# A change to a kernel

A Trainium2 kernel in raw Bass. Each change is traced through the code before it is run; then its result is given, and at the end why.

## The inputs

From the reference program:

~~~python
kernel_name = 'mk_xattn_ffn_d2_seqx_r4_4f4fe9'
~~~

The reference program's inputs, by name, type and shape:

~~~text
x: float32 [16, 256, 256]
ctx_1024: float32 [16, 256, 256]
L0_xattn_Wk: float32 [256, 256]
L0_xattn_Wv: float32 [256, 256]
L0_xattn_bv: float32 [256]
L0_xattn_Wq: float32 [256, 256]
L0_xattn_bq: float32 [256]
L0_xattn_Wo: float32 [256, 256]
L0_xattn_bo: float32 [256]
L0_ffn_ln_g: float32 [256]
L0_ffn_ln_b: float32 [256]
L0_ffn_wq: float32 [256, 256]
L0_ffn_wk: float32 [256, 256]
L0_ffn_wv: float32 [256, 256]
L0_ffn_wo: float32 [256, 256]
L0_ffn_gate_w: float32 [8, 256]
L0_ffn_w1: float32 [8, 256, 1024]
L0_ffn_b1: float32 [8, 1024]
L0_ffn_w2: float32 [8, 1024, 256]
L0_ffn_b2: float32 [8, 256]
L1_xattn_Wq: float32 [256, 256]
L1_xattn_bq: float32 [256]
L1_xattn_Wk: float32 [256, 256]
L1_xattn_bk: float32 [256]
L1_xattn_Wv: float32 [256, 256]
L1_xattn_bv: float32 [256]
L1_ffn_wq: float32 [256, 256]
L1_ffn_bq: float32 [256]
L1_ffn_wk: float32 [256, 256]
L1_ffn_bk: float32 [256]
L1_ffn_wv: float32 [256, 256]
L1_ffn_bv: float32 [256]
L1_ffn_wo: float32 [256, 256]
L1_ffn_bo: float32 [256]
L1_ffn_ln1_g: float32 [256]
L1_ffn_ln1_b: float32 [256]
L1_ffn_ln2_g: float32 [256]
L1_ffn_ln2_b: float32 [256]
L1_ffn_wr: float32 [256, 8]
L1_ffn_w1: float32 [8, 256, 1024]
L1_ffn_b1: float32 [8, 1024]
L1_ffn_w2: float32 [8, 1024, 256]
L1_ffn_b2: float32 [8, 256]
~~~

## The kernel

This version passes the check below. Parts that the changes do not touch are left out, as marked.

~~~python
from contextlib import ExitStack
from itertools import product as product_of
import concourse.bass as bass
from concourse import mybir
F32 = mybir.dt.float32
F32R = mybir.dt.float32r
I32 = mybir.dt.int32
ALU = mybir.AluOpType
ACT = mybir.ActivationFunctionType
AX = mybir.AxisListType.X
P = 128
EPS = 1e-5
SLOT = 32
PARTS = 3
MROW = PARTS * SLOT
C_MASK = {8: 0, 16: 4}
C_SEL, C_HALF, C_EPS, C_FIRST, C_BASE, C_TRI, C_IDENT, C_PAST, C_ID, C_ALL = 8, 12, 16, 20, 28, 36, 164, 292, 296, 328
ROW = 256 + 4
def now(eng, value):
    eng.compute_val(value)
    return value
def wait_first(eng, static, sem, value):
    value = now(eng, value)
    eng.wait_ge(*static)
    eng.wait_ge(sem, value)
class Events:
    def __init__(self, sem, names):
        self.sem, self.names, self.done = sem, names.split(), []
    def start(self, eng):
        eng.sem_inc(self.sem, 1)
    def before(self, rnd):
        return rnd * len(self.names) + 1
    def at(self, rnd, name):
        return rnd * len(self.names) + self.names.index(name) + 2
    def tick(self, name):
        assert self.names[len(self.done) % len(self.names)] == name, (self.names, self.done, name)
        self.done.append(name)
        return self.sem, 1
class Heads:
    def __init__(self, name, width, D, sem):
        self.width = width
        self.nh = SLOT // width
        self.slots = D // SLOT
# ... lines 44 to 57 left out
        self.os = sem(f"{name}_os")
def chain(*threads):
    for thread in threads:
        yield from thread
def steps(thread, n):
    for _ in range(n):
        next(thread)
def weave(main, side, n_main, n_side, tail):
    done = 0
    for i in range(n_main):
        next(main)
        while done < n_side and done * (n_main - tail) < (i + 1) * n_side:
            next(side)
            done += 1
    steps(side, n_side - done)
def idle(n):
    return iter([0] * n)
LIN1, LIN2, POST, HEADS_B, HEADS_D = 12, 18, 5, 26, 13
def schedule(fori, n, lin1, lin2, post, heads_b, heads_d, masks_b, masks_d):
    def round_(r, b=True, p=True, l=True, d=True, ahead=True, last=False):
        nxt = lin1(r + 1) if ahead else iter(())
        side = post(r - 2, last) if p else iter(())
        steps(side, 3 if p else 0)
        if b:
            masks_b(r)
        side = chain(side, lin2(r - 1, ahead) if l else iter(()), (next(nxt) for _ in range(2 * ahead)))
        weave(heads_b(r) if b else iter(()), side, HEADS_B * b, (POST - 3) * p + LIN2 * l + 2 * ahead, TAIL_B)
        steps(nxt, 2 * ahead)
        if d:
            masks_d(r - 1)
        weave(heads_d(r - 1) if d else iter(()), nxt, HEADS_D * d, (LIN1 - 4) * ahead, TAIL_D)
    round_(-1, b=False, p=False, l=False, d=False)
    round_(0, p=False, l=False, d=False)
    round_(1, p=False)
    with fori(2, n - 1) as r:
        round_(r)
    round_(n - 1, ahead=False)
    round_(n, b=False, ahead=False, last=True)
    round_(n + 1, b=False, l=False, d=False, ahead=False, last=True)
TAIL_B, TAIL_D = 5, 3
def layers(nc, a, out, scratch, sem, ident, ones, cst, logits, bank):
    B, S, D = a["x"].shape
    NE, _, FD = a["L0_ffn_w1"].shape
    DC, FC = D // P, FD // P
    assert S == 2 * P and DC == 2 and FC == 8 and B % NE == 0
    x_d = a["x"].rearrange("b (t p) d -> b p t d", p=P)
    ctx_d = a["ctx_1024"].rearrange("b (t p) d -> b p t d", p=P)
    res_d = out[0:B * S, :].rearrange("(b t p) d -> b p t d", p=P, t=2)
    tok_d = scratch["tokens"].rearrange("(b t p) d -> b p t d", p=P, t=2)
    w1_d = a["L0_ffn_w1"].rearrange("e (c p) f -> e p c f", p=P)
    w2_d = a["L0_ffn_w2"].rearrange("e (f p) d -> e p f d", p=P)
    with ExitStack() as stack:
        def sb(name, shape, dt=F32):
            return stack.enter_context(nc.sbuf_tensor(name, shape, dt))
        def tile(name, dt=F32):
            return sb(name, [P, 2, D], dt)
        MA, WA, MC, WvC = tile("MA"), tile("WA"), tile("MC"), tile("WvC")
        wB = {n: tile(f"wB_{n}") for n in ("wq", "wk", "wv", "wo")}
        wD = {n: tile(f"wD_{n}") for n in ("wq", "wk", "wv", "wo")}
        wr = sb("wr", [P, DC, NE])
        cols, b1T = sb("cols", [P, 24]), sb("b1T", [P, B, FC])
        rowA, rowbvC, rowu, rowbvD, rowboD, rowg2, rowb2 = (
# ... lines 120 to 126 left out
        AO = {8: tile("AO0"), 16: tile("AO1")}
        zT, prT, AOTD, H2T, XP, YD = pT, AOT, pT, XFT, XF, X2
        QH, QL, KH, KL = (t[:, :, :].bitcast(F32R) for t in (PR, cT, tile("KH"), AOT))
        diag = sb("diag", [P, 2, P])
        bn, mv = sb("bn", [P, 2, 6]), sb("mv", [P, 2, 2])
        uw, rr = sb("uw", [P, 4]), sb("rr", [P, 4])
        st = sb("st", [P, 20])
        W1, W2, B2 = sb("W1", [P, DC, FD]), sb("W2", [P, FC, D]), sb("B2", [P, 1, D])
        HT = sb("HT", [P, FC, 2 * P])
        KS = HT[:, :, :].rearrange("p (c g) t -> p c g t", c=DC)
        KSs = HT
        QS = {8: sb("QS0", [P, 8, D], F32R), 16: sb("QS1", [P, 8, D], F32R)}
        KM = {8: sb("KM0", [P, 8, 4, D], F32R), 16: sb("KM1", [P, 8, 2, D], F32R)}
        MX, MH, MT = sb("MX", [P, 2, 2, 4]), sb("MH", [P, 2, 2, 4], F32R), sb("MT", [P, 2, 2, P])
        PT = sb("PT", [P, 8, 2, D])
        VA = {w: sb(f"VA{w}", [P, 2, D // w * (w + 1) + SLOT - w - 1]) for w in (8, 16)}
        OS = sb("OS", [P, 8, D])
        rh = sb("rh", [P, 4, 4, 4])
        raw = {n: PT[:, i, :, :] for i, n in enumerate(("WqA", "WkA", "WvA", "WoA", "WqC", "WkC"))}
        vecs, b1rows = OS[0:24, 0, 0:P], OS[:, 1, 0:P]
        def halves(b):
            return bank[b][:, :].rearrange("p (c t) -> p c t", c=2)
        def row(t):
            return t[:, :, :].broadcast_to([P, 2, D])
        COLS = ["L0_xattn_bv", "L0_xattn_bq", "L0_ffn_ln_g", "L0_ffn_ln_b", "L1_xattn_bq", "L1_xattn_bk",
                "L1_ffn_bq", "L1_ffn_bk", "L1_ffn_ln1_g", "L1_ffn_ln1_b",
                "L1_ffn_ln2_g", "L1_ffn_ln2_b"]
        NV = 2 * len(COLS)
        def col(name, c):
            i = 2 * COLS.index(name) + c
            return cols[:, i:i + 1]
        s_load, s_zero, s_cst, s_setpe, s_set = (sem(n) for n in ("s_load", "s_zero", "s_cst", "s_setpe", "s_set"))
        s_x, s_cxA, s_cxC, s_w, s_store = (sem(n) for n in ("s_x", "s_cxA", "s_cxC", "s_w", "s_store"))
        s_stack = {(s, w): sem(f"s_stack_{w}{s}") for s in "BD" for w in "kq"}
        STACKED = 16 * PARTS * 4
        h0, h1 = Heads("h0", 8, D, sem), Heads("h1", 16, D, sem)
        pe = {"A": Events(sem("pe_A"), "nT cxT qT s pT cT o"),
              "B1": Events(sem("pe_B1"), "nT k q v"), "HB": Events(sem("pe_HB"), "os0 os1 os2 os3"),
              "B2": Events(sem("pe_B2"), "aoT wo xfT f0 f1 f2 f3 y"),
              "C": Events(sem("pe_C"), "nT cxT qT self s pT cT o"),
              "D1": Events(sem("pe_D1"), "nT k q v"), "HD": Events(sem("pe_HD"), "os0 os1"),
              "D2": Events(sem("pe_D2"), "aoT wo nT lg")}
        dve = {"A": Events(sem("dve_A"), "bn mv uw n cxT max nb pT rs x"),
               "B1": Events(sem("dve_B1"), "bn mv uw y n kl ql v"), "HB": Events(sem("dve_HB"), "rh0 os0 rh1 os1 rh2 os2 rh3 os3"),
               "B2": Events(sem("dve_B2"), "aoT xf xfT x"),
               "C": Events(sem("dve_C"), "bn mv uw n cxT c0 c max mxs mxc nb z rs diag pT x"),
               "D1": Events(sem("dve_D1"), "bn mv uw y n kl ql v"), "HD": Events(sem("dve_HD"), "rh0 os0 rh1 os1"),
               "D2": Events(sem("dve_D2"), "aoT xp bn mv uw n h2T lg")}
        pool = {"A": Events(sem("pool_A"), "r xb"), "B1": Events(sem("pool_B1"), "r"), "HB": Events(sem("pool_HB"), "x1 y"),
                "B2": Events(sem("pool_B2"), "xb"), "C": Events(sem("pool_C"), "r xb prT"), "D1": Events(sem("pool_D1"), "r yb"),
                "D2": Events(sem("pool_D2"), "r g h2 res")}
        act = {"A": Events(sem("act_A"), "nT qT exp cT"), "B1": Events(sem("act_B1"), "zT kh qh mask0 mask1"),
               "B2": Events(sem("act_B2"), "f0 f1 f2 f3"), "C": Events(sem("act_C"), "nT qT exp pn cT"),
               "D1": Events(sem("act_D1"), "zT kh qh mask0 mask1")}
        def wait(eng, table, part, rnd, name):
            eng.wait_ge(table[part].sem, table[part].at(rnd, name))
        block = stack.enter_context(nc.Block())
        rows = lambda n: a[n].rearrange("(c p) d -> p c d", p=P)
        loads = [(raw[n], rows(f"L0_xattn_{n[:2]}" if n[2] == "A" else f"L1_xattn_{n[:2]}")) for n in raw]
        loads += [(WvC[:, :, :], rows("L1_xattn_Wv"))]
        loads += [(w[n][:, :, :], rows(f"{layer}_ffn_{n}")) for w, layer in ((wB, "L0"), (wD, "L1")) for n in w]
# ... lines 188 to 194 left out
        NLOAD = 16 * len(loads)
        NSET = 11
        @block.sync
        def _(sp):
            def load_x(b):
                sp.dma_start(X0[:, :, :], x_d[b]).then_inc(s_x, 16)
            def load_cx(b, s):
                sp.dma_start(CX[:, :, :], ctx_d[b]).then_inc(s, 16)
            def load_w(b):
                e = now(sp, b % NE)
                sp.dma_start(W1[:, :, :], w1_d[e]).then_inc(s_w, 16)
                sp.dma_start(W2[:, :, :], w2_d[e]).then_inc(s_w, 16)
                sp.dma_start(B2[:, 0, :], a["L0_ffn_b2"][e].partition_broadcast(P)).then_inc(s_w, 16)
            def ready(table, part, rnd, name):
                value = now(sp, table[part].at(rnd, name))
                sp.wait_ge(s_cst, 1)
                sp.wait_ge(table[part].sem, value)
            load_x(0)
            load_cx(0, s_cxA)
            for dst, src in loads:
                sp.dma_start(dst, src).then_inc(s_load, 16)
            load_w(0)
            sp.wait_ge(s_cst, 1)
            slots_d = scratch["slots"].rearrange("(n p r) d -> n p (r d)", p=P, r=4)
            zeros = HT[:, :, :].rearrange("p f t -> p (f t)")
            for i in range(slots_d.shape[0]):
                sp.dma_start(slots_d[i], zeros[:, 0:4 * ROW]).then_inc(s_zero, 16)
            sp.wait_ge(s_zero, 16 * slots_d.shape[0])
            sp.sem_inc(s_store, 16)
            def stacks(part, s, width, b):
                for w, name, parts, heads_, rests_ in (("k", "kl", (0, 0, 1), KH, KL), ("q", "ql", (0, 1, 0), QH, QL)):
                    now(sp, b)
                    ready(dve, part, b, name)
                    dst = KS if w == "k" else QS[width][:, :, :].rearrange("p (c g) t -> p c g t", c=DC)
                    for k, rest in enumerate(parts):
                        for g in range(4):
                            src = (rests_ if rest else heads_)[g * SLOT:(g + 1) * SLOT, :, :].bitcast(F32)
                            sp.dma_start(dst[k * SLOT:(k + 1) * SLOT, :, g, :].bitcast(F32), src).then_inc(s_stack[s, w], 16)
            def lin1(b):
                first = isinstance(b, int) and b == 0
                yield from idle(6)
                if not first:
                    ready(pe, "A", b, "cT")
                    load_cx(now(sp, b - 1), s_cxC)
                else:
                    ready(pe, "A", b, "cT")
                    load_cx(1, s_cxA)
                    ready(dve, "A", b, "n")
                    ready(pool, "A", b, "xb")
                    load_x(1)
                yield
                yield from idle(3)
                stacks("B1", "B", 8, b)
                yield
                yield
            def lin2(b, more):
                yield from idle(6)
                if not (isinstance(b, int) and b == B - 1):
                    nb = now(sp, b + 1)
                    ready(pe, "B2", b, "y")
                    ready(pool, "B2", b, "xb")
                    load_w(nb)
                yield
                yield from idle(5)
                ready(pe, "C", b, "cT")
                if more:
                    nb = now(sp, b + 2)
                    load_cx(nb, s_cxA)
                    load_x(nb)
                elif b == B - 2:
                    load_cx(B - 1, s_cxC)
                yield
                yield from idle(3)
                stacks("D1", "D", 16, b)
                yield
                yield
            def post(b, last):
                yield from idle(2)
                ready(pool, "D2", b, "h2")
                sp.dma_start(tok_d[now(sp, b)], H2[:, :, :]).then_inc(s_store, 16)
                ready(pool, "D2", b, "res")
                sp.dma_start(res_d[now(sp, b)], RES[:, :, :]).then_inc(s_store, 16)
                yield
                yield from idle(2)
            schedule(sp.Fori, B, lin1, lin2, post, lambda b: idle(HEADS_B), lambda b: idle(HEADS_D), lambda b: None, lambda b: None)
            sp.wait_ge(s_store, 16 + B * 32)
        @block.gpsimd
        def _(g):
            def ready(sem_, value):
                wait_first(g, (s_cst, 1), sem_, value)
            g.memset(HT[:, :, :], 0.0).then_inc(s_cst, 1)
            g.memset(MT[:, :, :, :], 0.0)
            for w in VA:
                g.memset(VA[w][:, :, :], 0.0)
                g.memset(QS[w][:, :, :].bitcast(F32), 0.0)
                g.memset(KM[w][:, :, :, :].bitcast(F32), 0.0)
            g.memset(ones[:, :], 1.0).then_inc(s_cst, 1)
            def power(part, b):
                ready(dve[part].sem, dve[part].at(b, "uw"))
                g.tensor_tensor(rr[:, :], uw[:, :], cst[:, C_HALF:C_HALF + 4], ALU.pow).then_inc(*pool[part].tick("r"))
            g.wait_ge(s_load, NLOAD)
            g.wait_ge(s_set, NSET)
            for events in pool.values():
                events.start(g)
            def lin1(b):
                power("A", b)
                yield
                ready(dve["A"].sem, dve["A"].at(b, "n"))
                g.tensor_tensor(XB[:, :, :], X0[:, :, :], row(rowA), ALU.add).then_inc(*pool["A"].tick("xb"))
                yield
                yield from idle(5)
                power("B1", b)
                yield
                yield from idle(4)
            def heads_b(b):
                yield from idle(HEADS_B - 1)
                if not (isinstance(b, int) and b == 0):
                    ready(dve["B2"].sem, dve["B2"].at(b - 1, "x"))
                ready(dve["B1"].sem, dve["B1"].at(b, "n"))
                g.tensor_copy(X1c[:, :, :], X1[:, :, :]).then_inc(*pool["HB"].tick("x1"))
                g.tensor_copy(Yc[:, :, :], Y[:, :, :]).then_inc(*pool["HB"].tick("y"))
                yield
            def lin2(b, more):
                yield from idle(3)
                ready(s_w, b * 48 + 48)
                ready(pool["HB"].sem, pool["HB"].at(b, "x1"))
                ready(pool["D2"].sem, pool["D2"].before(b))
                g.tensor_tensor(XB[:, :, :], X1c[:, :, :], row(B2), ALU.add).then_inc(*pool["B2"].tick("xb"))
                yield
                yield from idle(2)
                power("C", b)
                yield
                ready(dve["C"].sem, dve["C"].at(b, "n"))
                g.tensor_tensor(XB[:, :, :], X2[:, :, :], row(rowbvC), ALU.add).then_inc(*pool["C"].tick("xb"))
                yield
                yield
                ready(act["C"].sem, act["C"].at(b, "qT"))
                g.tensor_tensor(prT[:, :, :], qT[:, :, :], nT[:, :, :], ALU.mult).then_inc(*pool["C"].tick("prT"))
                yield
                yield from idle(3)
                power("D1", b)
                yield
                ready(dve["D1"].sem, dve["D1"].at(b, "y"))
                g.tensor_tensor(YB[:, :, :], YD[:, :, :], row(rowboD), ALU.add).then_inc(*pool["D1"].tick("yb"))
                yield
                yield from idle(3)
            def post(b, last):
                yield
                power("D2", b)
                yield
                ready(s_store, 16 + b * 32)
                ready(dve["D2"].sem, dve["D2"].at(b, "n"))
                g.tensor_tensor(XB[:, :, :], N[:, :, :], row(rowg2), ALU.mult).then_inc(*pool["D2"].tick("g"))
                ready(pool["D2"].sem, pool["D2"].at(b, "g"))
                g.tensor_tensor(H2[:, :, :], XB[:, :, :], row(rowb2), ALU.add).then_inc(*pool["D2"].tick("h2"))
                g.tensor_tensor(RES[:, :, :], X3[:, :, :], XP[:, :, :], ALU.add).then_inc(*pool["D2"].tick("res"))
                yield
                yield from idle(2)
            schedule(g.Fori, B, lin1, lin2, post, heads_b, lambda b: idle(HEADS_D), lambda b: None, lambda b: None)
        @block.tensor
        def _(t):
            mm = t.matmul
            t.wait_ge(s_load, NLOAD)
            t.wait_ge(s_cst, 2)
            def turn(b, src):
                for c in range(2):
                    for r in range(2):
                        i = t.transpose(halves(b)[:, c, r * P:(r + 1) * P], src[:, r, c * P:(c + 1) * P], ident)
                return i
            def product(b, lhsT, rhs, m=2, last=True):
                for o in range(m):
                    for c in range(2):
                        i = mm(halves(b)[:, o, :], lhsT[:, c, o * P:(o + 1) * P], rhs[:, c, :], start=c == 0, stop=last and c == 1)
                return i
# ... lines 369 to 387 left out
                i = mm(bank[2][:, 0:D], col("L0_xattn_bv", c).broadcast_to([P, P]), nT[:, c, :], start=c == 0, stop=c == 1)
            i.then_inc(s_setpe, 1)
            for c in range(2):
                i = mm(bank[3][:, 0:D], col("L1_xattn_bk", c).broadcast_to([P, P]), qT[:, c, :], start=c == 0, stop=c == 1)
            i.then_inc(s_setpe, 1)
            t.wait_ge(s_set, NSET)
            for events in pe.values():
                events.start(t)
            def heads(part, before, s, h, b):
                V, K, Q, per = VA[h.width], KM[h.width], QS[h.width], h.width + 1
                base = {n: now(t, b * v) for n, v in dict(scored=h.slots * h.units, head=h.heads, slot=h.slots, group=h.groups).items()}
                for i, p in product_of(range(h.slots + 3), range(h.pairs)):
                    if (i, p) == (0, 0):
                        wait(t, act, before, b, "mask0")
                        t.wait_ge(s_stack[s, "q"], b * STACKED + STACKED)
                    if (i, p) == (h.slots // 2, 0):
                        wait(t, act, before, b, "mask1")
                    if i < h.slots:
                        for u in range(2 * p, 2 * p + 2):
                            r, pair = divmod(u, h.pairs)
                            n = i * h.units + u
                            if n >= 2:
                                t.wait_ge(h.maxed, base["scored"] + (n - 1))
                            mm(halves(n % 2), Q[0:MROW, i, r * P:(r + 1) * P], K[0:MROW, i, 2 * pair:2 * pair + 2, :], start=True, stop=True).then_inc(h.scored, 1)
                    if 1 <= i <= h.slots and p == 0:
                        t.wait_ge(h.parted, base["slot"] + i)
                        if i >= 2:
                            t.wait_ge(h.rows, base["slot"] + (i - 1))
                        for r in range(2):
                            x = t.transpose(bank[5][:, r * P:(r + 1) * P], MT[:, (i - 1) % 2, r, :], ident)
                        x.then_inc(h.turned, 1)
                    if 2 <= i <= h.slots + 1:
                        slot = i - 2
                        if p == 0:
                            t.wait_ge(h.rows, base["slot"] + (slot + 1))
                        for j in range(2 * p, 2 * p + 2):
# ... lines 424 to 426 left out
                            for kc in range(2):
                                x = mm(halves(2 + n % 2)[:, kc, :], K[:, slot, j, kc * P:(kc + 1) * P], Q[:, slot, :], start=True, stop=True)
                            x.then_inc(h.st, 1)
                    if i >= 3 and p == h.pairs - 1 and (i - 2) * h.nh % 4 == 0:
# ... lines 431 to 453 left out
            def lin1(b):
                yield from idle(2)
                if isinstance(b, int) and b < 2:
                    if b:
                        wait(t, dve, "B1", 0, "v")
                else:
                    wait(t, dve, "D1", b - 2, "v")
                E = pe["A"]
                wait(t, dve, "A", b, "n")
                turn(6, N).then_inc(*E.tick("nT"))
                t.wait_ge(s_cxA, b * 16 + 16)
                turn(7, CX).then_inc(*E.tick("cxT"))
                yield
                wait(t, act, "A", b, "nT")
                product(6, MA, nT).then_inc(*E.tick("qT"))
                yield
                wait(t, act, "A", b, "qT")
                wait(t, dve, "A", b, "cxT")
                product(7, qT, cxT).then_inc(*E.tick("s"))
                yield
                wait(t, act, "A", b, "exp")
                turn(6, PR).then_inc(*E.tick("pT"))
                yield
                wait(t, dve, "A", b, "pT")
                product(7, CX, pT).then_inc(*E.tick("cT"))
                yield
                wait(t, act, "A", b, "cT")
                product(6, cT, WA).then_inc(*E.tick("o"))
                yield
                yield
                E = pe["B1"]
                wait(t, dve, "B1", b, "n")
                turn(7, N).then_inc(*E.tick("nT"))
                yield
                wait(t, act, "B1", b, "zT")
                product(7, wB["wk"], zT).then_inc(*E.tick("k"))
                product(6, wB["wq"], zT).then_inc(*E.tick("q"))
                yield
                wait(t, dve, "B1", b, "ql")
                product(6, zT, wB["wv"]).then_inc(*E.tick("v"))
                yield
            def lin2(b, more):
                E = pe["B2"]
                if isinstance(b, int) and b == 0:
                    wait(t, dve, "B1", 1, "v")
                else:
                    wait(t, dve, "D2", b - 1, "lg")
# ... lines 501 to 510 left out
                for k in range(4):
                    if k >= 2:
                        wait(t, act, "B2", b, f"f{k - 2}")
                    product(7 - k % 2, W1[:, :, 2 * k * P:], XFT).then_inc(*E.tick(f"f{k}"))
                    if k % 2:
                        yield
                wait(t, act, "B2", b, "f3")
                for r in range(2):
                    for f in range(FC):
# ... lines 520 to 525 left out
                E = pe["C"]
# ... lines 527 to 530 left out
                yield
                wait(t, act, "C", b, "nT")
                product(6, MC, nT).then_inc(*E.tick("qT"))
                yield
# ... lines 535 to 541 left out
                yield
                wait(t, act, "C", b, "pn")
                turn(7, PR).then_inc(*E.tick("pT"))
                yield
# ... lines 546 to 552 left out
                yield
                wait(t, act, "C", b, "cT")
                product(7, cT, WvC).then_inc(*E.tick("o"))
                yield
                yield
                E = pe["D1"]
                wait(t, dve, "D1", b, "n")
                turn(6, N).then_inc(*E.tick("nT"))
                yield
                wait(t, act, "D1", b, "zT")
                product(6, wD["wk"], zT).then_inc(*E.tick("k"))
                product(7, wD["wq"], zT).then_inc(*E.tick("q"))
                yield
                wait(t, dve, "D1", b, "ql")
                product(7, zT, wD["wv"]).then_inc(*E.tick("v"))
                yield
            def post(b, last):
                E = pe["D2"]
                if last:
                    wait(t, dve, "D1", b, "v")
                else:
                    wait(t, dve, "B1", b + 2, "v")
                turn(6, AO[16]).then_inc(*E.tick("aoT"))
                yield
                wait(t, dve, "D2", b, "aoT")
                product(7, AOTD, wD["wo"]).then_inc(*E.tick("wo"))
                yield
                yield
                wait(t, dve, "D2", b, "n")
                turn(6, N).then_inc(*E.tick("nT"))
                yield
                wait(t, dve, "D2", b, "h2T")
                for r in range(2):
                    for c in range(2):
                        x = mm(bank[7][:, r * NE:(r + 1) * NE], H2T[:, c, r * P:(r + 1) * P], wr[:, c, :], start=c == 0, stop=c == 1)
                x.then_inc(*E.tick("lg"))
                yield
            schedule(t.Fori, B, lin1, lin2, post, lambda b: heads("HB", "B1", "B", h0, b), lambda b: heads("HD", "D1", "D", h1, b), lambda b: None, lambda b: None)
        @block.vector
        def _(v):
# ... lines 593 to 602 left out
            for n, (dst, b) in enumerate(((nT, 2), (qT, 3), (cxT, 4))):
                v.wait_ge(s_setpe, 2 + n)
                v.tensor_copy(dst[:, :, :], halves(b)).then_inc(s_set, 1)
            for n, (dst, b) in enumerate(((MA, 5), (WA, 6), (MC, 7))):
                v.wait_ge(s_setpe, 5 + n)
                v.tensor_copy(dst[:, :, :], halves(b)).then_inc(s_set, 1)
            v.wait_ge(s_setpe, 8)
            v.tensor_copy(qkbias[:, :], bank[0][:, NV:NV + 4]).then_inc(s_set, 1)
# ... lines 611 to 619 left out
            def moments(part, X, b):
                E = dve[part]
                for r in range(2):
                    x = v.bn_stats(bn[:, r, :], X[:, r, :])
                x.then_inc(*E.tick("bn"))
                wait_first(v, (s_cst, 2), E.sem, E.at(b, "bn"))
                for r in range(2):
                    x = v.bn_aggr(mv[:, r, :], bn[:, r, :])
                x.then_inc(*E.tick("mv"))
                wait(v, dve, part, b, "mv")
                v.tensor_scalar(uw[:, 0:2], mv[:, :, 1], EPS, None, ALU.add)
                v.tensor_scalar(uw[:, 2:4], mv[:, :, 1], 1.0 + EPS, EPS * EPS, ALU.mult, ALU.add).then_inc(*E.tick("uw"))
            def norm(dst, X, k):
                for r in range(2):
                    x = v.tensor_scalar(dst[:, r, :], X[:, r, :], mv[:, r, 0:1], rr[:, k + r:k + r + 1], ALU.subtract, ALU.mult)
                return x
            def take(part, bnk, dst, b, name):
                wait(v, pe, part, b, name)
                v.tensor_copy(dst[:, :, :], halves(bnk)).then_inc(*dve[part].tick(name))
            def rests(part, b, qbank, kbank, bias):
                for n, bnk, head, rest, name in (("k", kbank, KH, KL, "L1_ffn_bk"), ("q", qbank, QH, QL, "L1_ffn_bq")):
                    wait(v, act, part, b, n + "h")
                    if bias:
                        for c in range(2):
                            x = v.scalar_tensor_tensor(rest[:, c, :], halves(bnk)[:, c, :], col(name, c), head[:, c, :].bitcast(F32), ALU.add, ALU.subtract)
                    else:
                        x = v.tensor_tensor(rest, halves(bnk), head.bitcast(F32), ALU.subtract)
                    x.then_inc(*dve[part].tick(n + "l"))
            def values(part, b, w, bnk, bias):
                wait(v, pe, part, b, "v")
                for r in range(2):
                    dst = VA[w][:, r, 0:D // w * (w + 1)].rearrange("p (h d) -> p h d", d=w + 1)[:, :, 0:w]
                    src = halves(bnk)[:, r, :].rearrange("p (h d) -> p h d", d=w)
                    if bias:
                        x = v.tensor_tensor(dst, src, rowbvD[:, 0, :].rearrange("p (h d) -> p h d", d=w), ALU.add)
                    else:
                        x = v.tensor_copy(dst, src)
                x.then_inc(*dve[part].tick("v"))
            def heads(part, h, b):
                E, Q = dve[part], QS[h.width]
# ... lines 660 to 681 left out
                for q in range(h.groups // 2):
                    half, r = divmod(q, 2)
                    ps = bank[q % 2][:, :].rearrange("p (g j d) -> p g j d", g=4, j=4)
                    wait(v, pe, part, b, f"os{q}")
                    v.reciprocal(rh[:, q, :, :], ps[:, :, :, h.width]).then_inc(*E.tick(f"rh{q}"))
                    wait(v, dve, part, b, f"rh{q}")
                    v.tensor_tensor(AO[h.width][:, r, half * per:(half + 1) * per].rearrange("p (g j d) -> p g j d", g=4, j=4), ps[:, :, :, 0:h.width],
                                    rh[:, q, :, :].unsqueeze(3).broadcast_to([P, 4, 4, h.width]), ALU.mult).then_inc(*E.tick(f"os{q}"))
                    yield
            def lin1(b):
                E = dve["A"]
                v.wait_ge(s_x, b * 16 + 16)
                moments("A", X0, b)
                yield
                wait(v, pool, "A", b, "r")
                norm(N, X0, 0).then_inc(*E.tick("n"))
                yield
                take("A", 7, cxT, b, "cxT")
                yield
                yield
                wait(v, pe, "A", b, "s")
                v.tensor_reduce(st[:, 0:2], halves(7), AX, ALU.max).then_inc(*E.tick("max"))
                wait(v, dve, "A", b, "max")
                v.tensor_scalar(st[:, 2:4], st[:, 0:2], -float(D) ** -0.5, None, ALU.mult).then_inc(*E.tick("nb"))
                yield
                take("A", 6, pT, b, "pT")
                v.reciprocal(st[:, 6:8], st[:, 4:6]).then_inc(*E.tick("rs"))
                yield
                yield
                v.wait_ge(pool["HB"].sem, pool["HB"].before(b))
                wait(v, pe, "A", b, "o")
                wait(v, pool, "A", b, "xb")
                wait(v, dve, "A", b, "rs")
                for r in range(2):
                    x = v.scalar_tensor_tensor(X1[:, r, :], halves(6)[:, r, :], st[:, 6 + r:7 + r], XB[:, r, :], ALU.mult, ALU.add)
                x.then_inc(*E.tick("x"))
                wait(v, dve, "A", b, "x")
                moments("B1", X1, b)
                yield
                E = dve["B1"]
                wait(v, pool, "B1", b, "r")
                norm(Y, X1, 0).then_inc(*E.tick("y"))
                norm(N, X1, 2).then_inc(*E.tick("n"))
                yield
                yield
                rests("B1", b, 6, 7, False)
                yield
                values("B1", b, 8, 6, False)
                yield
            def lin2(b, more):
                E = dve["B2"]
# ... lines 733 to 748 left out
                E = dve["C"]
# ... lines 750 to 770 left out
                yield
                wait(v, act, "C", b, "pn")
                v.tensor_tensor(st[:, 14:16], st[:, 4:6], st[:, 8:10], ALU.add).then_inc(*E.tick("z"))
                wait(v, dve, "C", b, "z")
# ... lines 775 to 790 left out
                E = dve["D1"]
                wait(v, pool, "D1", b, "r")
                norm(YD, X3, 0).then_inc(*E.tick("y"))
                norm(N, X3, 2).then_inc(*E.tick("n"))
# ... lines 795 to 800 left out
            def post(b, last):
                E = dve["D2"]
                take("D2", 6, AOTD, b, "aoT")
                yield
                wait(v, pe, "D2", b, "wo")
                wait(v, pool, "D1", b, "yb")
                v.tensor_tensor(XP[:, :, :], halves(7), YB[:, :, :], ALU.add).then_inc(*E.tick("xp"))
                wait(v, dve, "D2", b, "xp")
                moments("D2", XP, b)
                yield
                wait(v, pool, "D2", b, "r")
                norm(N, XP, 0).then_inc(*E.tick("n"))
                yield
                wait(v, pe, "D2", b, "nT")
                for c in range(2):
                    x = v.tensor_scalar(H2T[:, c, :], halves(6)[:, c, :], col("L1_ffn_ln2_g", c), col("L1_ffn_ln2_b", c), ALU.mult, ALU.add)
                x.then_inc(*E.tick("h2T"))
                yield
                wait(v, pe, "D2", b, "lg")
                v.tensor_copy(logits[:, bass.ts(b, 2), :], bank[7][:, 0:2 * NE].rearrange("p (t e) -> p t e", t=2)).then_inc(*E.tick("lg"))
                yield
            schedule(v.Fori, B, lin1, lin2, post, lambda b: heads("HB", h0, b), lambda b: heads("HD", h1, b), lambda b: None, lambda b: None)
        @block.scalar
        def _(s_):
            s_.wait_ge(s_set, NSET)
            for events in act.values():
                events.start(s_)
            def take(part, bnk, dst, b, name, tick=None):
                wait(s_, pe, part, b, name)
                s_.activation(dst[:, :, :], halves(bnk), ACT.Copy).then_inc(*act[part].tick(tick or name))
            def take_cols(part, bnk, dst, b, name, tick, scale=None, bias=None):
                wait(s_, pe, part, b, name)
                for c in range(2):
                    kw = {} if scale is None else {"scale": col(scale, c)}
                    x = s_.activation(dst[:, c, :], halves(bnk)[:, c, :], ACT.Identity, bias=bias(c), **kw)
                x.then_inc(*act[part].tick(tick))
            def masks(part, s, w, b):
                s_.wait_ge(s_stack[s, "k"], b * STACKED + STACKED)
                for half in range(2):
                    for j in range(SLOT // w):
                        x = s_.activation(KM[w][0:MROW, 4 * half:4 * half + 4, j, :], KSs[0:MROW, 4 * half:4 * half + 4, :], ACT.Copy,
                                          scale=cst[0:MROW, C_MASK[w] + j:C_MASK[w] + j + 1])
                    x.then_inc(*act[part].tick(f"mask{half}"))
            def heads(n_steps, h, b):
                base = {n: now(s_, b * k) for n, k in dict(head=h.heads, group=h.groups).items()}
                def outputs(grp):
                    s_.wait_ge(h.pv, base["group"] + (grp + 1))
                    s_.activation(OS[:, grp, :], bank[4][:, 0:D], ACT.Copy).then_inc(h.os, 1)
                for i, p in product_of(range(h.slots + 3), range(h.pairs)):
                    for j in range(2 * p, 2 * p + 2) if 2 <= i <= h.slots + 1 else ():
                        n = (i - 2) * h.nh + j
                        s_.wait_ge(h.st, base["head"] + (n + 1))
                        if n >= 8:
                            s_.wait_ge(h.pv, base["group"] + (n // 4 - 1))
# ... lines 855 to 857 left out
                    yield
                yield from idle(n_steps - (h.slots + 3) * h.pairs)
            def lin1(b):
                yield from idle(2)
                take("A", 6, nT, b, "nT")
                yield
                take_cols("A", 6, qT, b, "qT", "qT", bias=lambda c: qkbias[:, c:c + 1])
                yield
                wait(s_, dve, "A", b, "nb")
                for r in range(2):
                    x = s_.activation(PR[:, r, :], halves(7)[:, r, :], ACT.Exp, bias=st[:, 2 + r:3 + r], scale=float(D) ** -0.5, accum_out=st[:, 4 + r:5 + r])
                x.then_inc(*act["A"].tick("exp"))
                yield
                yield
                take("A", 7, cT, b, "cT")
                yield
                yield from idle(2)
                take_cols("B1", 7, zT, b, "nT", "zT", "L0_ffn_ln_g", lambda c: col("L0_ffn_ln_b", c))
                yield
                take("B1", 7, KH, b, "k", "kh")
                take("B1", 6, QH, b, "q", "qh")
                yield
                yield
            def lin2(b, more):
                yield from idle(3)
                for k in range(4):
                    for f in (2 * k, 2 * k + 1):
                        if f % 2 == 0:
                            wait_first(s_, (s_set, NSET), pe["B2"].sem, pe["B2"].at(b, f"f{k}"))
                        x = s_.activation(HT[:, f, :], halves(7 - k % 2)[:, f % 2, :], ACT.Gelu, bias=b1T[:, bass.ts(b, 1), f])
                    x.then_inc(*act["B2"].tick(f"f{k}"))
                    if k % 2:
                        yield
                yield from idle(3)
                take("C", 6, nT, b, "nT")
                yield
                take_cols("C", 6, qT, b, "qT", "qT", bias=lambda c: qkbias[:, 2 + c:3 + c])
                yield
                wait(s_, dve, "C", b, "nb")
                for r in range(2):
                    x = s_.activation(PR[:, r, :], halves(6)[:, r, :], ACT.Exp, bias=st[:, 2 + r:3 + r], accum_out=st[:, 4 + r:5 + r])
                x.then_inc(*act["C"].tick("exp"))
                for r in range(2):
                    x = s_.activation(st[:, 8 + r:9 + r], bank[7][:, r:r + 1], ACT.Exp, bias=st[:, 2 + r:3 + r])
                x.then_inc(*act["C"].tick("pn"))
                yield
                yield
                take("C", 6, cT, b, "cT")
                yield
                yield from idle(2)
                take_cols("D1", 6, zT, b, "nT", "zT", "L1_ffn_ln1_g", lambda c: col("L1_ffn_ln1_b", c))
                yield
                take_cols("D1", 6, KH, b, "k", "kh", bias=lambda c: col("L1_ffn_bk", c))
                take_cols("D1", 7, QH, b, "q", "qh", bias=lambda c: col("L1_ffn_bq", c))
                yield
                yield
            schedule(s_.Fori, B, lin1, lin2, lambda b, last: idle(POST), lambda b: heads(HEADS_B, h0, b), lambda b: heads(HEADS_D, h1, b),
                     lambda b: masks("B1", "B", 8, b), lambda b: masks("D1", "D", 16, b))
def experts(nc, a, out, scratch, sem, ident, ones, cst, logits, bank):
    B, S, D = a["x"].shape
    T = B * S
    NE, _, FD = a["L1_ffn_w1"].shape
    NT, DC, FC = T // P, D // P, FD // P
    CAP = -(-T // 4)
    GAIN = 1.0 - 0.2
    HALF = 512
    HT4 = HALF // P
    NH = CAP // HALF
# ... lines 926 to 929 left out
    slots_d = scratch["slots"].rearrange("(e h r p) d -> (e h) p r d", h=NH, r=HT4, p=P)
    with ExitStack() as stack:
        def sb(name, shape, dt=F32):
            return stack.enter_context(nc.sbuf_tensor(name, shape, dt))
        def table(name):
            return sb(name, [P, NT, NE])
        pr, eq, key, m1, m2, l2, cum, tot, run, loc1, loc2, keep = (
            table(n) for n in ("pr", "eq", "key", "m1", "m2", "l2", "cum", "tot", "run", "loc1", "loc2", "keep"))
# ... lines 938 to 941 left out
        RING = 8
# ... lines 943 to 962 left out
        def load_weights(sp, i, e):
            sp.dma_start(W1[i][:, :, :], w1_d[e]).then_inc(s_w[i], 16)
            sp.dma_start(W2[i][:, :, :], w2_d[e]).then_inc(s_w[i], 16)
            sp.dma_start(B2[i][:, 0, :], a["L1_ffn_b2"][e].partition_broadcast(P)).then_inc(s_w[i], 16)
        @block.sync
        def _(sp):
# ... lines 969 to 977 left out
            for i in range(2):
                sp.dma_start(xg[i][:, :, :], slots_d[i]).then_inc(s_xg[i], 16)
            with sp.Fori(0, NE // 2) as k:
                ahead = [now(sp, (k * 4 + j + 2) % (NE * NH)) for j in range(4)]
# ... lines 982 to 985 left out
                for j in range(4):
                    sp.wait_ge(s_xt, turned[j])
                    sp.wait_ge(s_meta, known[j])
                    sp.dma_start(xg[j % 2][:, :, :], slots_d[ahead[j]]).then_inc(s_xg[j % 2], 16)
                    if j % 2 == 1:
                        sp.wait_ge(s_yb, done[j])
# ... lines 992 to 997 left out
        def _(g):
            g.dma_start(out[T:T + P, :], cst[:, 0:D]).then_inc(s_add, 16)
            g.wait_ge(s_routed, 1)
            for n in range(NT):
                g.wait_ge(s_tk[n % RING], 16 * (n // RING + 1))
                g.wait_ge(s_pay, n + 1)
                for put in (put1, put2):
                    g.indirect_dma_start(out=scratch["slots"], out_offset=bass.IndirectOffsetOnAxis(ap=put[:, n:n + 1], axis=0),
                                         in_=tk[:, n % RING, :], in_offset=None,
                                         bounds_check=NE * CAP - 1, oob_is_err=False).then_inc(s_sc[n % RING], 16)
            g.sem_inc(s_added, 1)
            with g.Fori(0, NE // 2) as k:
                for j in range(4):
                    for r in range(HT4):
# ... lines 1012 to 1017 left out
                        g.indirect_dma_start(out=out, out_offset=bass.IndirectOffsetOnAxis(ap=rows_[j % 2][:, r:r + 1], axis=0),
                                             in_=yo[j % 2][:, r, :], in_offset=None,
                                             bounds_check=T + P - 1, oob_is_err=True, compute_op=ALU.add).then_inc(s_add, 16)
        @block.tensor
        def _(t):
# ... lines 1023 to 1026 left out
            for i, m in enumerate((m1, m2)):
                t.wait_ge(s_ex, 1 + i)
                mm(bank[2 * i][:, 0:NT * NE], cst[:, C_TRI:C_TRI + P], flat(m), start=True, stop=True)
                mm(bank[2 * i + 1][:, 0:NT * NE], ones, flat(m), start=True, stop=True).then_inc(s_cum, 1)
            t.wait_ge(s_routed, 1)
            t.sem_inc(s_xt, 1)
            t.sem_inc(s_y, 1)
            def turn(i):
                for c in range(DC):
                    for r in range(HT4):
                        x = t.transpose(bank[c][:, r * P:(r + 1) * P], xg[i][:, r, c * P:(c + 1) * P], ident)
                x.then_inc(s_xt, 1)
            t.wait_ge(s_xg[0], 16)
            turn(0)
            with t.Fori(0, NE // 2) as k:
                for j in range(4):
                    u = k * 4 + j
                    i = j // 2
                    t.wait_ge(s_xv, u * DC + DC)
                    t.wait_ge(s_w[i], k * 48 + 48)
                    for f in range(FC):
# ... lines 1048 to 1081 left out
        def _(v):
            count = [0]
            def link(ins):
                count[0] += 1
                ins.then_inc(s_d, 1)
                v.wait_ge(s_d, count[0])
            def each(x):
                return x[:, :].unsqueeze(2).broadcast_to([P, NT, NE])
            def const(c):
                return cst[:, c:c + NE].unsqueeze(1).broadcast_to([P, NT, NE])
            A = lambda x: x[:, :, :]
            tt, sc = v.tensor_tensor, v.tensor_scalar
            link(v.tensor_reduce(mx[:, :], A(logits), AX, ALU.max))
            link(tt(A(pr), A(logits), each(mx), ALU.subtract))
            def first_max(src, m, dst):
                link(tt(A(eq), A(src), each(m), ALU.is_equal))
                link(tt(A(key), A(eq), const(C_FIRST), ALU.mult))
                link(v.tensor_reduce(kx[:, :], A(key), AX, ALU.max))
                link(tt(A(dst), A(key), each(kx), ALU.is_equal))
# ... lines 1101 to 1128 left out
            def use(m, loc, t_, g_, f_, put):
                link(v.scalar_tensor_tensor(A(keep), A(loc), float(CAP), A(m), ALU.is_lt, ALU.mult))
                link(v.tensor_reduce(g_[:, :], A(keep), AX, ALU.add))
                link(tt(A(key), A(keep), A(pr), ALU.mult))
                link(v.tensor_reduce(t_[:, :], A(key), AX, ALU.add))
                link(sc(A(key), A(loc), float(CAP - 1), None, ALU.min))
                link(tt(A(key), A(key), const(C_BASE), ALU.add))
                link(tt(A(key), A(key), A(m), ALU.mult))
                link(v.tensor_reduce(f_[:, :], A(key), AX, ALU.add))
                link(sc(w[:, :], g_[:, :], -float(NE * CAP), float(NE * CAP), ALU.mult, ALU.add))
                link(tt(w[:, :], w[:, :], f_[:, :], ALU.add))
                link(v.tensor_copy(put[:, :], w[:, :]))
# ... lines 1141 to 1163 left out
            def take(i):
                for c in range(DC):
                    v.tensor_copy(xgT[i][:, c, :], bank[c][:, :]).then_inc(s_xv, 1)
# ... lines 1167 to 1188 left out
def program(nc, a, out):
    B, S, D = a["x"].shape
    T, NE = B * S, a["L1_ffn_w1"].shape[0]
    CAP = -(-T // 4)
    scratch = {n: nc.dram_tensor(f"{n}_dram", shape, F32, kind="Internal").ap()
               for n, shape in (("tokens", (T, D)), ("slots", (NE * CAP, ROW)))}
    with ExitStack() as stack:
        def sem(name):
            return stack.enter_context(nc.semaphore(name))
        cst_t = stack.enter_context(nc.sbuf_tensor("cst", [P, C_ALL], F32))
        ones_t = stack.enter_context(nc.sbuf_tensor("ones", [P, P], F32))
        logits = stack.enter_context(nc.sbuf_tensor("logits", [P, T // P, NE], F32))
        bank = [stack.enter_context(nc.psum_tensor(f"bank{i}", [P, 512], F32)) for i in range(8)]
# ... lines 1202 to 1204 left out
_UNUSED = ("L0_ffn_gate_w",)
# ... lines 1206 to 1209 left out
    for width, at in C_MASK.items():
# ... lines 1211 to 1222 left out
def kernel(**inputs):
# ... lines 1224 to 1230 left out
    B, S, D = named["x"].shape
    named["constants"] = constants(named["L1_ffn_w1"].shape[0], -(-B * S // 4), B * S)
    for name, v in named.items():
        arrays[f"in_{name}_dram"] = v
        args[name] = nc.dram_tensor(f"in_{name}_dram", v.shape, _mybir.dt.from_np(v.dtype), kind="ExternalInput").ap()
    out = nc.dram_tensor("out_0_dram", (B * S + P, D), _mybir.dt.from_np(named["x"].dtype), kind="ExternalOutput").ap()
# ... lines 1237 to 1240 left out
~~~

## The check

Each version is built for the chip and then run in the instruction-level simulator with its race detector on. The run must end, and the outputs must be finite and agree with the reference within bounds. A version can fail by a data race, a semaphore race, a deadlock, NaN or inf, wrong values, a read of memory that it has not written, or a refusal by the build. The simulator fills memory that was never written with NaN and refuses most reads of bytes that still belong to an earlier tile.

## Change 1, to the kernel above

~~~diff
--- before.py
+++ after.py
@@ -73,19 +73,21 @@
 def idle(n):
     return iter([0] * n)
 LIN1, LIN2, POST, HEADS_B, HEADS_D = 12, 18, 5, 26, 13
+LEAD_POST, LEAD_LIN1, AHEAD = 2, 2, 2
+TAIL_B, TAIL_D = 5, 3
 def schedule(fori, n, lin1, lin2, post, heads_b, heads_d, masks_b, masks_d):
     def round_(r, b=True, p=True, l=True, d=True, ahead=True, last=False):
         nxt = lin1(r + 1) if ahead else iter(())
         side = post(r - 2, last) if p else iter(())
-        steps(side, 3 if p else 0)
+        steps(side, LEAD_POST * p)
         if b:
             masks_b(r)
-        side = chain(side, lin2(r - 1, ahead) if l else iter(()), (next(nxt) for _ in range(2 * ahead)))
-        weave(heads_b(r) if b else iter(()), side, HEADS_B * b, (POST - 3) * p + LIN2 * l + 2 * ahead, TAIL_B)
-        steps(nxt, 2 * ahead)
+        side = chain(side, lin2(r - 1, ahead) if l else iter(()), (next(nxt) for _ in range(AHEAD * ahead)))
+        weave(heads_b(r) if b else iter(()), side, HEADS_B * b, (POST - LEAD_POST) * p + LIN2 * l + AHEAD * ahead, TAIL_B)
+        steps(nxt, LEAD_LIN1 * ahead)
         if d:
             masks_d(r - 1)
-        weave(heads_d(r - 1) if d else iter(()), nxt, HEADS_D * d, (LIN1 - 4) * ahead, TAIL_D)
+        weave(heads_d(r - 1) if d else iter(()), nxt, HEADS_D * d, (LIN1 - AHEAD - LEAD_LIN1) * ahead, TAIL_D)
     round_(-1, b=False, p=False, l=False, d=False)
     round_(0, p=False, l=False, d=False)
     round_(1, p=False)
@@ -94,7 +96,6 @@
     round_(n - 1, ahead=False)
     round_(n, b=False, ahead=False, last=True)
     round_(n + 1, b=False, l=False, d=False, ahead=False, last=True)
-TAIL_B, TAIL_D = 5, 3
 def layers(nc, a, out, scratch, sem, ident, ones, cst, logits, bank):
     B, S, D = a["x"].shape
     NE, _, FD = a["L0_ffn_w1"].shape
@@ -144,6 +145,14 @@
         rh = sb("rh", [P, 4, 4, 4])
         raw = {n: PT[:, i, :, :] for i, n in enumerate(("WqA", "WkA", "WvA", "WoA", "WqC", "WkC"))}
         vecs, b1rows = OS[0:24, 0, 0:P], OS[:, 1, 0:P]
+        PART_RESTS = {"k": (False, False, True), "q": (False, True, False)}
+        def stacked(width, w, part, g):
+            stack_ = KS if w == "k" else QS[width][:, :, :].rearrange("p (c g) t -> p c g t", c=DC)
+            src = {"k": (KH, KL), "q": (QH, QL)}[w][PART_RESTS[w][part]]
+            return (stack_[part * SLOT:(part + 1) * SLOT, :, g, :].bitcast(F32),
+                    src[g * SLOT:(g + 1) * SLOT, :, :].bitcast(F32))
+        slots_d = scratch["slots"].rearrange("(n p r) d -> n p (r d)", p=P, r=4)
+        NZERO = 16 * slots_d.shape[0]
         def halves(b):
             return bank[b][:, :].rearrange("p (c t) -> p c t", c=2)
         def row(t):
@@ -158,7 +167,8 @@
         s_load, s_zero, s_cst, s_setpe, s_set = (sem(n) for n in ("s_load", "s_zero", "s_cst", "s_setpe", "s_set"))
         s_x, s_cxA, s_cxC, s_w, s_store = (sem(n) for n in ("s_x", "s_cxA", "s_cxC", "s_w", "s_store"))
         s_stack = {(s, w): sem(f"s_stack_{w}{s}") for s in "BD" for w in "kq"}
-        STACKED = 16 * PARTS * 4
+        s_rests = {(s, w): sem(f"s_rests_{w}{s}") for s in "BD" for w in "kq"}
+        STACKED, RESTED = 16 * (PARTS - 1) * 4, 16 * 4
         h0, h1 = Heads("h0", 8, D, sem), Heads("h1", 16, D, sem)
         pe = {"A": Events(sem("pe_A"), "nT cxT qT s pT cT o"),
               "B1": Events(sem("pe_B1"), "nT k q v"), "HB": Events(sem("pe_HB"), "os0 os1 os2 os3"),
@@ -215,21 +225,19 @@
                 sp.dma_start(dst, src).then_inc(s_load, 16)
             load_w(0)
             sp.wait_ge(s_cst, 1)
-            slots_d = scratch["slots"].rearrange("(n p r) d -> n p (r d)", p=P, r=4)
             zeros = HT[:, :, :].rearrange("p f t -> p (f t)")
             for i in range(slots_d.shape[0]):
                 sp.dma_start(slots_d[i], zeros[:, 0:4 * ROW]).then_inc(s_zero, 16)
-            sp.wait_ge(s_zero, 16 * slots_d.shape[0])
+            sp.wait_ge(s_zero, NZERO)
             sp.sem_inc(s_store, 16)
             def stacks(part, s, width, b):
-                for w, name, parts, heads_, rests_ in (("k", "kl", (0, 0, 1), KH, KL), ("q", "ql", (0, 1, 0), QH, QL)):
+                for w in "kq":
                     now(sp, b)
-                    ready(dve, part, b, name)
-                    dst = KS if w == "k" else QS[width][:, :, :].rearrange("p (c g) t -> p c g t", c=DC)
-                    for k, rest in enumerate(parts):
-                        for g in range(4):
-                            src = (rests_ if rest else heads_)[g * SLOT:(g + 1) * SLOT, :, :].bitcast(F32)
-                            sp.dma_start(dst[k * SLOT:(k + 1) * SLOT, :, g, :].bitcast(F32), src).then_inc(s_stack[s, w], 16)
+                    ready(act, part, b, w + "h")
+                    for part_, rest in enumerate(PART_RESTS[w]):
+                        for g in range(4) if not rest else ():
+                            dst, src = stacked(width, w, part_, g)
+                            sp.dma_start(dst, src).then_inc(s_stack[s, w], 16)
             def lin1(b):
                 first = isinstance(b, int) and b == 0
                 yield from idle(6)
@@ -292,8 +300,15 @@
             def power(part, b):
                 ready(dve[part].sem, dve[part].at(b, "uw"))
                 g.tensor_tensor(rr[:, :], uw[:, :], cst[:, C_HALF:C_HALF + 4], ALU.pow).then_inc(*pool[part].tick("r"))
+            def rests(part, s, width, b):
+                for w in "kq":
+                    ready(dve[part].sem, dve[part].at(b, w + "l"))
+                    for i in range(4):
+                        dst, src = stacked(width, w, PART_RESTS[w].index(True), i)
+                        g.dma_start(dst, src).then_inc(s_rests[s, w], 16)
             g.wait_ge(s_load, NLOAD)
             g.wait_ge(s_set, NSET)
+            g.wait_ge(s_zero, NZERO)
             for events in pool.values():
                 events.start(g)
             def lin1(b):
@@ -305,7 +320,10 @@
                 yield from idle(5)
                 power("B1", b)
                 yield
-                yield from idle(4)
+                yield from idle(2)
+                rests("B1", "B", 8, b)
+                yield
+                yield
             def heads_b(b):
                 yield from idle(HEADS_B - 1)
                 if not (isinstance(b, int) and b == 0):
@@ -337,7 +355,10 @@
                 ready(dve["D1"].sem, dve["D1"].at(b, "y"))
                 g.tensor_tensor(YB[:, :, :], YD[:, :, :], row(rowboD), ALU.add).then_inc(*pool["D1"].tick("yb"))
                 yield
-                yield from idle(3)
+                yield
+                rests("D1", "D", 16, b)
+                yield
+                yield
             def post(b, last):
                 yield
                 power("D2", b)
@@ -400,6 +421,7 @@
                     if (i, p) == (0, 0):
                         wait(t, act, before, b, "mask0")
                         t.wait_ge(s_stack[s, "q"], b * STACKED + STACKED)
+                        t.wait_ge(s_rests[s, "q"], b * RESTED + RESTED)
                     if (i, p) == (h.slots // 2, 0):
                         wait(t, act, before, b, "mask1")
                     if i < h.slots:
@@ -836,6 +858,7 @@
                 x.then_inc(*act[part].tick(tick))
             def masks(part, s, w, b):
                 s_.wait_ge(s_stack[s, "k"], b * STACKED + STACKED)
+                s_.wait_ge(s_rests[s, "k"], b * RESTED + RESTED)
                 for half in range(2):
                     for j in range(SLOT // w):
                         x = s_.activation(KM[w][0:MROW, 4 * half:4 * half + 4, j, :], KSs[0:MROW, 4 * half:4 * half + 4, :], ACT.Copy,
~~~

### Trace

1. Hunks in order.
   - `schedule`: adds `LEAD_POST, LEAD_LIN1, AHEAD = 2, 2, 2`. The leading `post` steps go from 3 to 2. The lin1 counts keep their values (2, 2, 12-4=8).
   - `TAIL_B, TAIL_D` move up.
   - `PART_RESTS`, `stacked`, `slots_d` and `NZERO` are hoisted.
   - Semaphores: four `s_rests` are new. STACKED goes from 192 to 16*2*4=128, and RESTED=64.
   - SP `stacks`: waits act `kh`/`qh` instead of dve `kl`/`ql` and sends only the head parts.
   - Pool: waits `s_zero`, and the new `rests` sends KL/QL parts to HT/QS.
   - Pool lin1/lin2: idles are replaced.
   - PE heads and Act `masks` each gain an `s_rests` wait.

2. Step counts.
   - Pool lin1: r 0, xb 1, idle 2-6, power 7, idle 8-9, rests 10, empty 11. That is 12.
   - Pool lin2: idle 0-2, xb 3, idle 4-5, power 6, xb 7, empty 8, prT 9, idle 10-12, power 13, yb 14, empty 15, rests 16, empty 17. That is 18.
   - SP `stacks` sits at lin1 step 10 and lin2 step 16. Act `kh`/`qh` and dve `rests` in lin1 sit at step 10 too.
   - Side total in a middle round is 3+18+2=23, and the chain really yields 23. With n_main 26 and tail 5 it drains by main step 21. Round 1 gives 20, and round n+1 gives 3 with no main.

3. Are the same parts moved? The old k tuple (0,0,1) is now (F,F,T), and q (0,1,0) is (F,T,F). `index(True)` gives 2 for k (rows 64:96) and 1 for q (rows 32:64). SP sends two parts by four g, 8 DMAs, which gives 128. Pool sends 4, which gives 64. All rows 0:96 are covered, and SP and Pool write disjoint rows. The source choice (KH,KL)[bool] is right.

4. Can Pool issue these? Both sides are F32 through `bitcast`, SBUF to SBUF, with no cast and no transpose, and partitions come from dim 0. The Trainium skill's DMA page places plain copies on the GpSimd queue as legal. Each waiter takes the full count of its own semaphore: 64 at b=0, 128 at b=1, 64B at the last. The page's warning about partial counts is therefore met, provided no later round adds early.

5. Can a later round add early?
   - Pool k of the next B1 waits dve `kl`, which waits act `kh`. Act issues that after `masks_b`, where it waited on `s_rests`.
   - Pool q waits dve `ql`, then act `qh`, then pe `q`. PE issues that after heads step (0,0), which waited.
   - SP's k and q now wait act `kh`/`qh` directly, and the same two chains apply to `s_stack`.
   - For the D set, `masks_d`/`heads_d` of the previous b run a full round earlier. Increments are ordered with waits.

6. Does HT receive new k parts while still in use?
   - B1 k parts for r+1 go out during `heads_d`. Its earlier reader is `masks_d(r-1)`, before `kh` on the strictly FIFO Act queue. The FFN `y` matmuls of lin2(r-1) precede pe `k`, and the skill states that matmuls complete in program order.
   - D1 parts at lin2 step 16: the Gelus are earlier on Act and `y` is earlier on PE. Act `kh` waits pe `k`.
   - Zero fill: SP's zero DMAs read HT. SP waits NZERO, and Pool now has `g.wait_ge(s_zero, NZERO)`. That order no longer rests on SP alone.

7. Does QS get overwritten under PE? `heads_b(r)` finishes on PE before B1 `q` of r+1 (lin1 step 10, after the weave). `heads_d(r-2)` is in round r-1, before D1 `q` of r-1. Both senders reach QS only through act `qh`, which waits pe `q`. The Pool memsets precede the second `s_cst` increment, which PE awaits.

8. Source KH: dve `kl` reads KH, and SP's DMA no longer implies that read is done. The next KH write is Act D1 `kh`. Act passed `masks_b`, whose new `s_wait` on `s_rests[...,"k"]` implies Pool's wait on dve `kl`. The lost implication is restored, and the SP reads are covered by `s_stack`.

9. Source KL=AOT: Pool's DMA reads it. The next writers are dve B2 `aoT` and dve `kl`.
   - B2 `aoT` needs PE's turn, issued after heads (0,0), which waits mask0, which follows the `s_rests` k wait.
   - After D1, dve B1 `kl` waits act `kh`, behind `masks_d`.
   - No earlier writer is visible.

10. Sources QL=cT and QH=PR.
   - After B1, the printed writes to them in C are Act's: exp waits dve `nb`, itself behind dve `ql` and PE's score product; act `cT` waits PE. PE passed (0,0) with both q waits.
   - After D1, lin1 exp is step 4 and cT step 6. Only 4 steps (0 to 3) precede `heads_d`, and `weave` calls `next(main)` first.
   - In round 0 there is no `heads_d`, but `heads_b(0)` already waited.

11. What else leaned on SP having waited dve? `load_x(nb)` in lin2 waits only pe C `cT`. PE reaches that after waiting dve `ql` of lin1(r), behind dve's X0 reads. Dve `x` waited pool `xb`, so Pool's X0 read is behind it too. `load_x(1)` keeps explicit waits on both. `load_cx` and `load_w` wait their PE and Pool readers explicitly.

12. The moved `post` step. Step 2 (dve norm N, Pool g/h2/res, SP stores) now follows the first heads step on every engine. The post uses banks 6 and 7; the printed heads use 0 to 5. Between dve `moments` and `norm`, heads step 0 would do harm if it touched mv or rr. Lines 660 to 681 are left out, so this is not guessed at. `XB`, H2 and RES keep their order against lin2, since the post chain still ends before lin2 starts.

13. Could this lock up? PE post step 1 needs nothing from step 2. Heads (0,0) waits mask0, stack and rests. Those come from Act, SP and Pool at lin1 step 10 and from `masks_b`, all earlier in the common order. Pool reaches rests behind power B1 and needs only dve `kl`/`ql`, which wait on Act. Act's `masks_b` waits Pool work already behind. Pool's blocking in D1 rests precedes its `heads_b` copy, and dve D1 needs no HB event of that round. No cycle appears.

14. Names: `act`, `dve`, `KS`, `QS` and `DC` are bound before use in closures. `NZERO` uses `scratch`, an argument. Four more semaphores are small against the 256 on the core, of which some are reserved, though the total cannot be formed.

15. Weighing: the riskiest new access is Pool's DMA of KL into HT. It is closed by `s_.wait_ge(s_rests[s, "k"], b * RESTED + RESTED)` on one side and dve `kl` behind act `kh` on the other. No fault was found. What remains is the hidden heads code beside the moved post step, so the forecast is a pass.

Verdict before the run: it passes the check (chance of passing: 88 in 100).

### Result

The version passed the check.

## Why change 1 passed

A near version failed with a data race:

~~~text
RaceCondition: Single-core race (core 0)
WRITE(HT) without proper synchronization with prior op READ(HT) that updates s_zero to 256, but this WRITE only waited on s_zero >= 0. Both are SDMA packets (numbered per (queue, engine) ring, over the whole run, in the order their producers registered them): prior is packets on HWDGE queue of SP (qSPDynamicHW) engines 0,1,2,3,4,5,6,7,8,9,10,11,12,13,14,15 (#57 on engine 0); current is packets on SWDGE queue 0 (qPoolDynamic) engines 0,1,2,3,4,5,6,7,8,9,10,11,12,13,14,15 (#0 on engine 0): different DMA queues, and nothing but a waited semaphore orders packets across queues. Remedy: wait the ear [cut]
[cut]
~~~

From that version to this one:

~~~diff
--- before.py
+++ after.py
@@ -152,4 +152,6 @@
             return (stack_[part * SLOT:(part + 1) * SLOT, :, g, :].bitcast(F32),
                     src[g * SLOT:(g + 1) * SLOT, :, :].bitcast(F32))
+        slots_d = scratch["slots"].rearrange("(n p r) d -> n p (r d)", p=P, r=4)
+        NZERO = 16 * slots_d.shape[0]
         def halves(b):
             return bank[b][:, :].rearrange("p (c t) -> p c t", c=2)
@@ -224,9 +226,8 @@
             load_w(0)
             sp.wait_ge(s_cst, 1)
-            slots_d = scratch["slots"].rearrange("(n p r) d -> n p (r d)", p=P, r=4)
             zeros = HT[:, :, :].rearrange("p f t -> p (f t)")
             for i in range(slots_d.shape[0]):
                 sp.dma_start(slots_d[i], zeros[:, 0:4 * ROW]).then_inc(s_zero, 16)
-            sp.wait_ge(s_zero, 16 * slots_d.shape[0])
+            sp.wait_ge(s_zero, NZERO)
             sp.sem_inc(s_store, 16)
             def stacks(part, s, width, b):
@@ -308,4 +309,5 @@
             g.wait_ge(s_load, NLOAD)
             g.wait_ge(s_set, NSET)
+            g.wait_ge(s_zero, NZERO)
             for events in pool.values():
                 events.start(g)
~~~

The most fragile place is Pool's first DMA write into `HT`. SP's zero fill reads that buffer as `zeros`, covering `zeros[:, 0:4 * ROW]`, which is 1040 of the 2048 elements per partition. Pool's k rests write rows 64 to 95 of `KS`, a view of `HT`.

Before this change SP issued both. Its wait on the full `s_zero` count stood ahead of `stacks`, so that one queue's program was enough. The rests now leave on Pool's queue. Their own wait, dve `kl`, leads back through act `kh` and PE to the projections, and no printed link in that chain depends on `s_zero`.

`g.wait_ge(s_zero, NZERO)` closes this. `NZERO` is 16 times `slots_d.shape[0]`, and the message's 256 gives 16 fills.

The near version lacked the line. Its message names exactly this pair: a WRITE(HT) on `qPoolDynamic`, packet #0, against a READ(HT) on `qSPDynamicHW` that updates `s_zero` to 256, where the writer had waited only for `s_zero >= 0`.

The deciding rule is in the message: nothing but a waited semaphore orders packets across queues. The DMA skill page agrees that the completion semaphore is the only ordering available. In later rounds, the added `s_rests` waits in `masks` and in PE's `heads` hold the reused buffers.

On a chip. No chip run of this version is shown, and a pass in the simulator leaves that open.

The trace in hindsight. The forecast was right. Step 6 decided it: it quoted `g.wait_ge(s_zero, NZERO)` and said the order "no longer rests on SP alone". Step 15 then ranked the later-round `s_rests` wait as the closing line; the near run shows that the `s_zero` wait guards the first DMA write.

Step 8 quotes "new `s_wait`"; the line is `s_.wait_ge(s_rests[s, "k"], b * RESTED + RESTED)`. Step 12 says the moved step "now follows the first heads step on every engine"; rounds n and n+1 run with `b=False`, so no `heads_b` step precedes it there.

Steps 6, 9 and 12 lean on partly left-out PE and vector code. The pass settles, for the simulator, the open doubt about hidden heads code in step 12. The step counts and the 128 and 64 totals recount correctly.

To carry over. When DMA writes move from one issuing queue to another, list every wait that stood earlier in the old queue's program, setup waits included, and check that the new queue waits for each on the same buffer, as with `s_zero` and `HT` here.
